# A change to a kernel

A Trainium2 kernel in Tile for eight cores. Each change is traced through the code before it is run; then its result is given, and at the end why.

## The inputs

From the reference program:

~~~python
kernel_name = 'mk_conv_preact_d1_conv_nchw384_9683d1'
_drawn_inputs = setup_float32
def setup_float32(seed: int = 0):
    np.random.seed(seed)
    _w = jnp.asarray
    def _rec_inputs():
        import jax
        import jax.numpy as jnp
        _gk = jax.random.key(0)
        x = -0.0002221 + 1 * jax.random.normal(jax.random.fold_in(_gk, 1), (16, 384, 64, 64), jnp.float32)
        return x
    x = _rec_inputs()
    def _L0_conv_setup():
        import jax, jax.numpy as jnp
        import numpy as np
        DIM = 384
        HEAD_DIM = 32
        NUM_HEADS = DIM // HEAD_DIM
        DOWN = 2
        EPS = 1e-12
        def conv1x1(x, w, b):
            y = jnp.einsum('oc,bchw->bohw', w, x)
            if b is not None:
                y = y + b[None, :, None, None]
            return y
        key = jax.random.key(0)
        ks = jax.random.split(key, 7)
        s = 1.0 / np.sqrt(DIM)
        x = jax.random.normal(ks[0], (16, DIM, 64, 64), dtype=jnp.float32)
        qk_w = jax.random.normal(ks[1], (2 * DIM, DIM), dtype=jnp.float32) * s
        qk_b = jax.random.normal(ks[2], (2 * DIM,), dtype=jnp.float32) * 0.02
        v_w = jax.random.normal(ks[3], (DIM, DIM), dtype=jnp.float32) * s
        v_b = jax.random.normal(ks[4], (DIM,), dtype=jnp.float32) * 0.02
        proj_w = jax.random.normal(ks[5], (DIM, DIM), dtype=jnp.float32) * s
        proj_b = jax.random.normal(ks[6], (DIM,), dtype=jnp.float32) * 0.02
        temperature = jnp.ones((NUM_HEADS, 1, 1), dtype=jnp.float32)
        return {'x': x, 'qk_w': qk_w, 'qk_b': qk_b, 'v_w': v_w, 'v_b': v_b, 'proj_w': proj_w, 'proj_b': proj_b, 'temperature': temperature}
    _L0_conv_all = _L0_conv_setup()
    _L0_conv_in = {k: v for k, v in _L0_conv_all.items() if k in ('qk_w', 'qk_b', 'v_w', 'v_b', 'proj_w', 'proj_b', 'temperature', )}
    del _L0_conv_all
    return {
        "x": x,
        "L0_conv_qk_w": _L0_conv_in["qk_w"],
        "L0_conv_qk_b": _L0_conv_in["qk_b"],
        "L0_conv_v_w": _L0_conv_in["v_w"],
        "L0_conv_v_b": _L0_conv_in["v_b"],
        "L0_conv_proj_w": _L0_conv_in["proj_w"],
        "L0_conv_proj_b": _L0_conv_in["proj_b"],
        "L0_conv_temperature": _L0_conv_in["temperature"],
    }
def setup_float32(seed=0):
    import zlib
    import numpy as np
    out = dict(_drawn_inputs(seed))
    spreads = {'L0_conv_temperature': (1.0, 0.6)}
    factors = {'L0_conv_qk_w': 36.521, 'L0_conv_qk_b': 64.0, 'L0_conv_v_b': 22.959}
    for name, (base, spread) in spreads.items():
        noise = np.random.default_rng([zlib.crc32(name.encode()), seed]).standard_normal(out[name].shape)
        drawn = base * np.exp(spread * noise) if base else spread * noise
        out[name] = jnp.asarray(drawn.astype(out[name].dtype))
    for name, factor in factors.items():
        out[name] = (out[name] * factor).astype(out[name].dtype)
    return out
def setup_inputs():
    return {k: jnp.asarray(v).astype(jnp.bfloat16) for k, v in setup_float32(0).items()}
~~~

## The kernel

This version passes the check below.

~~~python
from concourse import bass, mybir
from concourse.libnrt import ArmIdentity, PhysicalAddress
from concourse.replica_groups import get_dma_mask_from_physical
BF = mybir.dt.bfloat16
F32 = mybir.dt.float32
ALU = mybir.AluOpType
AF = mybir.ActivationFunctionType
AX = mybir.AxisListType
ET = mybir.EngineType
C = 384
KC = 3
UPX = 1024
NU = 4
NB = 2
NPIX = 4096
NDS = 1024
FLOOR = (1e-12 / 32.0) ** 2
def input_shard_spec():
    return {"x": (("core_a", "core_b", "hbm"), None, None, None)}
def _arm_table():
    table = {}
    for k in range(512):
        arm = ArmIdentity(k, n=512)
        table[(arm.node_id_4, arm.logical)] = arm.pa
    return table
def kernel(tc, ins, outs):
    nc = tc.nc
    out = outs[0]
    x = ins["x"]
    qk_w, qk_b = ins["L0_conv_qk_w"], ins["L0_conv_qk_b"]
    v_w, v_b = ins["L0_conv_v_w"], ins["L0_conv_v_b"]
    p_w, p_b = ins["L0_conv_proj_w"], ins["L0_conv_proj_b"]
    temp = ins["L0_conv_temperature"]
    phys = _arm_table()
    xv = x.rearrange("b (k p) h w -> b p k (h w)", p=128)
    ov = out.rearrange("b (k p) h w -> b p k (h w)", p=128)
    with (
        tc.sbuf_pool(name="persist", bufs=1) as pp,
        tc.sbuf_pool(name="work", bufs=1) as wp,
        tc.sbuf_pool(name="recvp", bufs=1) as rp,
        tc.psum_pool(name="ps", bufs=1) as psp,
        nc.allow_non_contiguous_dma(reason="small vectors"),
    ):
        recv = [
            [rp.tile([128, 2, KC, 512], BF, name=f"recv_{s}_{j}") for j in range(2)]
            for s in range(1, 8)
        ]
        def ps(name, tag, shape=(128, 512), dt=F32):
            return psp.tile(list(shape), dt, name=name, tag=tag, bufs=1)
        with tc.collective(
            replica_groups=[list(range(8))],
            shared_outs=[t[:] for r in recv for t in r],
            sems=16,
        ) as cc:
            arrive = [[cc.sems[2 * (s - 1) + j] for j in range(2)] for s in range(1, 8)]
            credit = cc.sems[14:16]
            pieces = []
            first_tile = pp.tile([128, 2, KC, 256], BF, name="x_first")
            for b in range(NB):
                cuts = [256, 256, 512] if b == 0 else []
                cuts += [UPX] * ((NPIX - sum(cuts)) // UPX)
                px, row = 0, []
                for j, n in enumerate(cuts):
                    h = min(n, 512)
                    if n == 256:
                        t = first_tile[:, j : j + 1]
                    else:
                        t = pp.tile([128, n // h, KC, h], BF, name=f"x_{b}_{j}")[:]
                    row.append((t, px, n))
                    px += n
                pieces.append(row)
            def halves(b):
                out_ = []
                for t, px, n in pieces[b]:
                    h = min(n, 512)
                    out_ += [(t[:, j], px + j * h, h) for j in range(n // h)]
                return out_
            wqk = pp.tile([128, 6, C], BF, name="wqk")
            wv = pp.tile([128, KC, C], BF, name="wv")
            pw = pp.tile([128, KC, C], BF, name="pw")
            bcol = pp.tile([128, 2 * KC], BF, name="bcol")
            vbc = pp.tile([128, KC], BF, name="vbc")
            pbc = pp.tile([128, KC], BF, name="pbc")
            tcol = pp.tile([128, KC], BF, name="tcol")
            def load_x(b):
                for ap, px, n in sorted(halves(b), key=lambda h: (h[2] == 256, h[1])):
                    nc.sync.dma_start(out=ap, in_=xv[b][:, :, px : px + n])
            load_x(0)
            nc.sync.dma_start(out=wqk[:], in_=qk_w.rearrange("(t p) c -> p t c", p=128))
            nc.sync.dma_start(out=bcol[:], in_=qk_b.rearrange("(k p) -> p k", p=128))
            tv = temp.rearrange("(b g) i j -> g (b i j)", g=4)
            for g in range(4):
                nc.sync.dma_start(
                    out=tcol[32 * g : 32 * g + 32, :],
                    in_=tv[g : g + 1, :].broadcast_to([32, KC]),
                )
            nc.sync.dma_start(out=pw[:], in_=p_w.rearrange("(t p) c -> p t c", p=128))
            nc.sync.dma_start(out=wv[:], in_=v_w.rearrange("(t p) c -> p t c", p=128))
            nc.sync.dma_start(out=vbc[:], in_=v_b.rearrange("(k p) -> p k", p=128))
            nc.sync.dma_start(out=pbc[:], in_=p_b.rearrange("(k p) -> p k", p=128))
            load_x(1)
            ident = pp.tile([128, 128], BF, name="ident")
            indt = pp.tile([128, KC, 32], F32, name="indt")
            indTt = pp.tile([128, C], F32, name="indTt")
            gst = [pp.tile([128, 4], F32, name=f"gs{b}") for b in range(NB)]
            first_y = pp.tile([128, 2, KC, 256], BF, name="y_first")
            ones = pp.tile([128, 512], BF, name="ones")
            negs = pp.tile([128, 128], BF, name="negs")
            xT = pp.tile([128, 2 * NU, 400], BF, name="xT")
            adiag = pp.tile([128, KC, 128], BF, name="adiag")
            wqkT = [pp.tile([128, KC, C], BF, name=f"ws{q}") for q in range(2)]
            T01 = [pp.tile([128, KC, 2, 9], F32, name=f"T{b}") for b in range(NB)]
            trow = pp.tile([128, 2 * C], BF, name="trow")
            t2 = pp.tile([128, C], BF, name="t2")
            indb = pp.tile([128, 32], BF, name="indb")
            onesf = pp.tile([128, 1], F32, name="onesf")
            nc.scalar.preload_act_table_set("natural_log_exp_and_others")
            nc.vector.memset(ones[:], 1.0)
            nc.vector.memset(negs[:], -1.0 / NDS)
            for b in range(NB):
                nc.vector.memset(T01[b][:], 0.0)
                nc.vector.memset(gst[b][:], 0.0)
            nc.vector.memset(xT[:, :, C : C + 1], 1.0)
            nc.vector.memset(adiag[:], 0.0)
            nc.vector.memset(trow[:], 0.0)
            nc.vector.memset(t2[:], 0.0)
            nc.vector.memset(onesf[:], 1.0 / (12 * NPIX))
            nc.gpsimd.memset(ident[:], 0.0)
            nc.gpsimd.affine_select(
                out=ident[:], in_=ident[:], compare_op=ALU.not_equal, fill=1.0,
                base=0, pattern=[[-1, 128]], channel_multiplier=1,
            )
            tcs = pp.tile([128, KC], F32, name="tcs")
            def make_indicators():
                nc.gpsimd.memset(indt[:], 1.0 / (12 * NPIX))
                nc.gpsimd.affine_select(
                    out=indt[:], in_=indt[:], compare_op=ALU.is_ge, fill=0.0,
                    base=0, pattern=[[128, KC], [-12, 32]], channel_multiplier=1,
                )
                nc.gpsimd.affine_select(
                    out=indt[:], in_=indt[:], compare_op=ALU.is_ge, fill=0.0,
                    base=11, pattern=[[-128, KC], [12, 32]], channel_multiplier=-1,
                )
                nc.gpsimd.tensor_scalar(indb[:], indt[:, 2, :], 12.0 * NPIX, None, ALU.mult)
            def make_indicators_t():
                nc.gpsimd.memset(indTt[:], 1.0)
                nc.gpsimd.affine_select(
                    out=indTt[:], in_=indTt[:], compare_op=ALU.is_ge, fill=0.0,
                    base=0, pattern=[[1, C]], channel_multiplier=-12,
                )
                nc.gpsimd.affine_select(
                    out=indTt[:], in_=indTt[:], compare_op=ALU.is_ge, fill=0.0,
                    base=11, pattern=[[-1, C]], channel_multiplier=12,
                )
            def warm(n, tag, cols=512):
                t = ps("warm", tag)
                for _ in range(n):
                    nc.tensor.matmul(
                        t[:, 0:cols], lhsT=ones[:, 0:128], rhs=ones[:, 0:cols], start=True, stop=True
                    )
            def copy(eng, out_, in_):
                if eng is nc.scalar:
                    nc.scalar.copy(out_, in_)
                else:
                    eng.tensor_copy(out_, in_)
            def batch(b):
                first = b == 0
                sml = nc.gpsimd if first else nc.vector
                V = nc.vector
                T = T01[b]
                hv = halves(b)
                spans = [[] for _ in range(2 * NU)]
                for ap, px, n in hv:
                    spans[px // 512].append((ap, px % 512, n))
                G = [ps(f"G{k}", f"A{k}") for k in range(KC)]
                srow = ps("srow", "C0")
                rows = [
                    wp.tile([128, KC, 256], BF, name=f"rows{i}", tag="rows", bufs=3)
                    for i in range(2 * NU)
                ]
                tps, sqs = {}, {}
                last = 2 * NU - 1
                if first:
                    sqp = ps("sqp", "D1")
                proc = [*range(1, 2 * NU), 0] if first else [*range(2 * NU)]
                def square(i, k):
                    on_pool = first and k == 2 and i < last
                    on_act = (k < 2 and (i, k) != (4, 1)) or not first
                    tag = "sq" if on_pool else ("junka" if on_act else "junkv")
                    junk = wp.tile([128, 512], BF, name=tag, tag=tag, bufs=2 if on_pool else 1)
                    for j, (ap, off, n) in enumerate(spans[proc[i]]):
                        src, dst = ap[:, k, :], junk[:, off : off + n]
                        acc = T[:, k, 1, i + j : i + j + 1]
                        if on_pool:
                            nc.gpsimd.tensor_tensor(dst, src, src, ALU.mult)
                            sqs[i] = junk
                        elif on_act:
                            nc.scalar.activation(dst, src, AF.Square, accum_out=acc)
                        else:
                            V.scalar_tensor_tensor(
                                out=dst, in0=src, scalar=1.0, in1=src,
                                op0=ALU.mult, op1=ALU.mult, accum_out=acc,
                            )
                def square_sum(i):
                    for j in range(4):
                        nc.tensor.matmul(
                            sqp[:, 0:32], lhsT=sqs[i][:, j * 128 : j * 128 + 128], rhs=indb[:],
                            start=(i == 0 and j == 0), stop=(i == last - 1 and j == 3),
                        )
                def row_add(i):
                    for j, (ap, off, n) in enumerate(spans[proc[i]]):
                        rv = ap.rearrange("p k (r a w) -> p k r a w", a=2, w=64)
                        for k in range(KC):
                            dst = rows[i][:, k, off // 2 : (off + n) // 2].rearrange(
                                "p (r w) -> p r w", w=64
                            )
                            if i < last:
                                V.tensor_tensor(dst, rv[:, k, :, 0], rv[:, k, :, 1], ALU.add)
                            else:
                                V.scalar_tensor_tensor(
                                    out=dst, in0=rv[:, k, :, 0], scalar=1.0, in1=rv[:, k, :, 1],
                                    op0=ALU.mult, op1=ALU.add, accum_out=T[:, k, 0, 1 + j : 2 + j],
                                )
                def transp(i):
                    tp = tps[i] = ps(f"tp{i}", f"B{i % 2}")
                    for k in range(KC):
                        v = rows[i][:, k, :].rearrange("p (w e) -> p e w", e=2)
                        for j in range(2):
                            nc.tensor.matmul(
                                tp[:, k * 128 : (k + 1) * 128], lhsT=v[:, j], rhs=ident[:],
                                start=(j == 0), stop=(j == 1),
                            )
                def gram(i):
                    st, sp = i == 0, i >= 2 * NU - 2
                    skip = i == 2 * NU - 1
                    for k in range(KC):
                        nc.tensor.matmul(
                            G[k][:, k * 128 : C + 1], lhsT=xT[:, i, k * 128 : (k + 1) * 128],
                            rhs=xT[:, i, k * 128 : C + 1], start=st, stop=sp, skip_group_check=skip,
                        )
                    nc.tensor.matmul(
                        srow[:, 0:C], lhsT=negs[:], rhs=xT[:, i, 0:C], start=st, stop=skip
                    )
                wT = [None] * KC
                def w_transpose(k):
                    wT[k] = ps(f"wT{k}", ("B0", "B1", "D0")[k], (128, 2 * C), BF)
                    for o in range(6):
                        nc.tensor.transpose(
                            wT[k][:, o * 128 : (o + 1) * 128], wqk[:, o, k * 128 : (k + 1) * 128], ident[:]
                        )
                for i in range(2 * NU):
                    row_add(i)
                    transp(i)
                    if i == last:
                        copy(V, xT[:, i - 1, 0:C], tps[i - 1][:, 0:C])
                    for k in range(KC):
                        square(i, k)
                    if 0 < i < last:
                        copy(V, xT[:, i - 1, 0:C], tps[i - 1][:, 0:C])
                    if i > 0:
                        if first:
                            square_sum(i - 1)
                        gram(i - 1)
                if first:
                    make_indicators_t()
                    nc.gpsimd.tensor_scalar(tcs[:], tcol[:], float(2**30), None, ALU.mult)
                copy(nc.scalar, xT[:, last, 0:C], tps[last][:, 0:C])
                for k in range(KC):
                    V.tensor_copy(T[:, k, 0, 0:1], G[k][:, C : C + 1])
                if first:
                    sqc = wp.tile([128, 32], F32, name="sqc", tag="sqc", bufs=1)
                    V.tensor_copy(sqc[:], sqp[:, 0:32])
                gram(last)
                gp = ps("gp", "D1")
                for k in range(KC):
                    nc.tensor.matmul(
                        gp[0:32, 0:18], lhsT=indt[:, k, :],
                        rhs=T[:, k].rearrange("p a b -> p (a b)"),
                        start=(k == 0), stop=(k == KC - 1),
                    )
                if first:
                    nc.tensor.matmul(
                        gp[0:32, 17:18], lhsT=sqc[:], rhs=onesf[:], start=False, stop=True,
                        skip_group_check=True,
                    )
                for k in (2, 0, 1):
                    w_transpose(k)
                sc = wp.tile([128, KC], F32, name="sc", tag="sc", bufs=2)
                for k in range(KC):
                    V.tensor_copy(sc[:, k : k + 1], G[k][:, C : C + 1])
                srow_sb = wp.tile([128, C], F32, name="srow_sb", tag="srow_sb")
                nc.scalar.copy(srow_sb[:], srow[:, 0:C])
                gs = gst[b][0:32]
                V.tensor_reduce(gs[:, 0:2], gp[0:32, 0:18].rearrange("p (a b) -> p a b", a=2), AX.X, ALU.add)
                V.scalar_tensor_tensor(
                    out=gs[:, 2:3], in0=gs[:, 0:1], scalar=gs[:, 0:1], in1=gs[:, 1:2],
                    op0=ALU.mult, op1=ALU.subtract,
                )
                V.tensor_scalar(gs[:, 2:3], gs[:, 2:3], 0.0, 1e-5, ALU.min, ALU.subtract)
                nc.scalar.activation(gs[:, 3:4], gs[:, 2:3], AF.Ln, scale=-1.0)
                nc.scalar.activation(gs[:, 1:2], gs[:, 3:4], AF.Exp, scale=-0.5)
                Gc = wp.tile([128, KC, C], BF, name="Gc", tag="Gc", bufs=1)
                for k in range(KC):
                    V.scalar_tensor_tensor(
                        out=Gc[:, k, k * 128 : C], in0=srow_sb[:, k * 128 : C], scalar=sc[:, k : k + 1],
                        in1=G[k][:, k * 128 : C], op0=ALU.mult, op1=ALU.add,
                    )
                if first:
                    warm(3, "C0", 256)
                low = ps("low", "C0", (128, C), BF)
                nc.tensor.transpose(low[:, 0:128], Gc[:, 0, 128:256], ident[:])
                nc.tensor.transpose(low[:, 128:256], Gc[:, 0, 256:384], ident[:])
                bp = ps("bp", "D1")
                for k in range(KC):
                    nc.tensor.matmul(
                        bp[:, 2 * k : 2 * k + 2],
                        lhsT=indTt[:, k * 128 : (k + 1) * 128], rhs=gst[b][:, 0:2],
                        start=True, stop=True,
                    )
                nc.tensor.transpose(low[:, 256:384], Gc[:, 1, 256:384], ident[:])
                nc.scalar.copy(Gc[:, 1, 0:128], low[:, 0:128])
                nc.scalar.copy(Gc[:, 2, 0:256], low[:, 128:384])
                mr = wp.tile([128, KC, 2], F32, name="mr", tag="mr", bufs=2)
                V.tensor_copy(mr[:], bp[:, 0:6].rearrange("p (k t) -> p k t", t=2))
                ws = wqkT
                def w_scale(eng, part, k):
                    src = wT[k][:, part * C : (part + 1) * C]
                    if eng is nc.scalar:
                        nc.scalar.activation(ws[part][:, k, :], src, AF.Copy, scale=mr[:, k, 1:2])
                    else:
                        V.tensor_scalar(ws[part][:, k, :], src, mr[:, k, 1:2], None, ALU.mult)
                uf = wp.tile([128, KC], F32, name="uf", tag="uf", bufs=2)
                ub = wp.tile([128, KC], BF, name="ub", tag="ub", bufs=2)
                sml.tensor_scalar(uf[:], sc[:], 1.0 / NPIX, None, ALU.mult)
                V.tensor_tensor(ub[:], uf[:], mr[:, :, 0], ALU.subtract)
                w_scale(nc.scalar, 1, 0)
                w_scale(V, 1, 1)
                w_scale(nc.scalar, 1, 2)
                w_scale(V, 0, 1)
                w_scale(V, 0, 0)
                w_scale(nc.scalar, 0, 2)
                nm = wp.tile([128, KC, 2], BF, name="nm", tag="nm", bufs=2)
                nf = wp.tile([128, KC], F32, name="nf", tag="nf", bufs=2)
                sml.tensor_scalar(nf[:], mr[:, :, 0], -1.0, None, ALU.mult)
                sml.tensor_copy(nm[:, :, 0], nf[:])
                sml.tensor_tensor(nm[:, :, 1], nf[:], nm[:, :, 0], ALU.subtract)
                H = [wp.tile([128, KC, C], BF, name=f"H{p}", tag=f"H{p}", bufs=1) for p in range(2)]
                E = [wp.tile([128, KC, C], BF, name=f"E{p}", tag=f"E{p}", bufs=1) for p in range(2)]
                hp = [None, None]
                def h_one(part, k, c):
                    nc.tensor.matmul(
                        hp[part][c][:, 0:C], lhsT=Gc[:, k, c * 128 : (c + 1) * 128],
                        rhs=ws[part][:, k, :], start=(k == 0), stop=(k == KC - 1),
                    )
                def h_col(part, c):
                    for k in range(KC):
                        h_one(part, k, c)
                def h_mm(part, tags):
                    hp[part] = [ps(f"H{part}{c}", tags[c]) for c in range(KC)]
                    for k in range(KC):
                        for c in range(KC):
                            h_one(part, k, c)
                def h_evac(part, c, eng):
                    if eng is nc.scalar:
                        nc.scalar.activation(H[part][:, c, :], hp[part][c][:, 0:C], AF.Copy, scale=1.0 / 16384)
                    else:
                        V.tensor_scalar(H[part][:, c, :], hp[part][c][:, 0:C], 1.0 / 16384, None, ALU.mult)
                def e_mul(part, c):
                    V.tensor_tensor(E[part][:, c, :], H[part][:, c, :], ws[part][:, c, :], ALU.mult)
                h_mm(1, ("A0", "A1", "A2"))
                tp = ps("tcol", "D1")
                for j in range(2 * KC):
                    part, d = divmod(j, KC)
                    for k in range(KC):
                        nc.tensor.matmul(
                            tp[:, j : j + 1], lhsT=ws[part][:, k, d * 128 : (d + 1) * 128],
                            rhs=ub[:, k : k + 1], start=(k == 0), stop=(k == KC - 1),
                        )
                tc_b = wp.tile([128, 2 * KC], BF, name="tc_b", tag="tc_b", bufs=1)
                tq2 = wp.tile([128, KC], F32, name="tq2", tag="tq2", bufs=1)
                V.tensor_tensor(tc_b[:], tp[:, 0 : 2 * KC], bcol[:], ALU.add)
                for c in range(KC):
                    h_evac(1, c, nc.scalar)
                    e_mul(1, c)
                hp[0] = [ps(f"H0{c}", ("B0", "B1", "D0")[c]) for c in range(KC)]
                h_col(0, 0)
                trp = [None, None]
                for part in (1, 0):
                    trp[part] = ps(f"trow{part}", ("C0", "D1")[part])
                    for d in range(KC):
                        j = part * KC + d
                        nc.tensor.matmul(
                            trp[part][0:1, d * 128 : (d + 1) * 128], lhsT=tc_b[:, j : j + 1], rhs=ident[:],
                            start=True, stop=True,
                        )
                h_col(0, 1)
                h_col(0, 2)
                nc.scalar.copy(trow[0:1, C : 2 * C], trp[1][0:1, 0:C])
                V.tensor_tensor(t2[0:1, :], trow[0:1, C : 2 * C], trow[0:1, C : 2 * C], ALU.mult)
                V.tensor_tensor(tq2[:], tc_b[:, 0:KC], tc_b[:, 0:KC], ALU.mult)
                h_evac(0, 0, nc.scalar)
                e_mul(0, 0)
                h_evac(0, 1, nc.scalar)
                e_mul(0, 1)
                h_evac(0, 2, nc.scalar)
                e_mul(0, 2)
                nc.scalar.copy(trow[0:1, 0:C], trp[0][0:1, 0:C])
                nn = ps("nn", "C0")
                t2k = t2[:].rearrange("p (d g e) -> p d g e", d=KC, g=4)
                for g in range(4):
                    gsl = slice(32 * g, 32 * g + 32)
                    for k in range(KC):
                        ev = E[1][:, k, :].rearrange("p (d g e) -> p d g e", d=KC, g=4)
                        nc.tensor.matmul(
                            nn[gsl, 0:96], lhsT=ones[:, 0:32], rhs=ev[:, :, g], start=(k == 0), stop=False,
                        )
                    nc.tensor.matmul(
                        nn[gsl, 0:96], lhsT=ones[:, 0:32], rhs=t2k[:, :, g], start=False, stop=True,
                    )
                for d in range(KC):
                    for k in range(KC):
                        nc.tensor.matmul(
                            nn[:, 96 + d : 97 + d], lhsT=E[0][:, k, d * 128 : (d + 1) * 128],
                            rhs=ones[:, 0:1], start=(k == 0), stop=(k == KC - 1),
                        )
                S = ps("S", "D1")
                for g in range(4):
                    gsl = slice(32 * g, 32 * g + 32)
                    for d in range(KC):
                        hs = slice(d * 128 + 32 * g, d * 128 + 32 * g + 32)
                        for k in range(KC):
                            nc.tensor.matmul(
                                S[gsl, 32 * d : 32 * d + 32], lhsT=ws[0][:, k, hs],
                                rhs=H[1][:, k, hs], start=(k == 0), stop=False,
                            )
                        nc.tensor.matmul(
                            S[gsl, 32 * d : 32 * d + 32], lhsT=trow[:, hs],
                            rhs=trow[:, C + hs.start : C + hs.stop], start=False, stop=True,
                        )
                pTp = [ps(f"pT{k}", f"A{k}", (128, C), BF) for k in range(KC)]
                for k in range(KC):
                    for o in range(KC):
                        nc.tensor.transpose(
                            pTp[k][:, o * 128 : (o + 1) * 128], pw[:, o, k * 128 : (k + 1) * 128], ident[:]
                        )
                if first:
                    warm(6, "B0", 512)
                nrm = wp.tile([128, 99], F32, name="nrm", tag="nrm", bufs=1)
                V.tensor_scalar(nrm[:, 0:96], nn[:, 0:96], FLOOR, None, ALU.max)
                V.tensor_tensor(nrm[:, 96:99], nn[:, 96:99], tq2[:], ALU.add)
                V.tensor_scalar(nrm[:, 96:99], nrm[:, 96:99], FLOOR, None, ALU.max)
                nc.scalar.activation(nrm[:], nrm[:], AF.Ln, scale=float(2**30))
                nc.scalar.activation(nrm[:], nrm[:], AF.Exp, scale=-0.5)
                L = wp.tile([128, KC, 32], F32, name="L", tag="L", bufs=1)
                rq = wp.tile([128, KC], F32, name="rq", tag="rq", bufs=1)
                def bc(t):
                    return t[:].unsqueeze(2).broadcast_to([128, KC, 32])
                def flat(t):
                    return t[:].rearrange("p d e -> p (d e)")
                V.tensor_tensor(rq[:], tcs[:], nrm[:, 96:99], ALU.mult)
                V.tensor_tensor(flat(L), S[:, 0:96], nrm[:, 0:96], ALU.mult)
                V.tensor_tensor(L[:], L[:], bc(rq), ALU.mult)
                mx = wp.tile([128, KC], F32, name="mx", tag="mx", bufs=1)
                V.tensor_reduce(mx[:], L[:], AX.X, ALU.max)
                V.tensor_tensor(L[:], L[:], bc(mx), ALU.subtract)
                nc.scalar.activation(L[:], L[:], AF.Exp)
                for g in range(4):
                    gsl = slice(32 * g, 32 * g + 32)
                    copy(nc.scalar if g >= 2 or not first else nc.gpsimd, adiag[gsl, :, gsl], L[gsl])
                sm = wp.tile([128, KC], F32, name="sm", tag="sm", bufs=1)
                V.tensor_reduce(sm[:], L[:], AX.X, ALU.add)
                rs = wp.tile([128, KC], F32, name="rs", tag="rs", bufs=1)
                V.reciprocal(rs[:], sm[:])
                pTs = wp.tile([128, KC, C], BF, name="pTs", tag="pTs", bufs=1)
                for e in range(KC):
                    if e == 1:
                        nc.scalar.activation(pTs[:, e, :], pTp[e][:], AF.Copy, scale=rs[:, e : e + 1])
                    else:
                        V.tensor_scalar(pTs[:, e, :], pTp[e][:], rs[:, e : e + 1], None, ALU.mult)
                PA = wp.tile([128, KC, C], BF, name="PA", tag="PA", bufs=1)
                pap = [ps(f"PA{e}", ("B0", "B1", "D0")[e]) for e in range(KC)]
                for e in range(KC):
                    nc.tensor.matmul(pap[e][:, 0:C], lhsT=adiag[:, e, :], rhs=pTs[:, e, :], start=True, stop=True)
                copy(nc.scalar, PA[:, 0, :], pap[0][:, 0:C])
                copy(V, PA[:, 1, :], pap[1][:, 0:C])
                copy(nc.scalar, PA[:, 2, :], pap[2][:, 0:C])
                weff = wp.tile([128, KC, C], BF, name="weff", tag="weff", bufs=1)
                wep = [ps(f"We{c}", ("A0", "A1", "A2")[c]) for c in range(KC)]
                for c in range(KC):
                    for e in range(KC):
                        nc.tensor.matmul(
                            wep[c][:, 0:C], lhsT=wv[:, e, c * 128 : (c + 1) * 128], rhs=PA[:, e, :],
                            start=(e == 0), stop=(e == KC - 1),
                        )
                def w_evac(eng, c, lo, hi):
                    if eng is nc.scalar:
                        nc.scalar.activation(weff[:, c, lo:hi], wep[c][:, lo:hi], AF.Copy, scale=mr[:, c, 1:2])
                    else:
                        V.tensor_scalar(weff[:, c, lo:hi], wep[c][:, lo:hi], mr[:, c, 1:2], None, ALU.mult)
                w_evac(V, 0, 0, C)
                w_evac(nc.scalar, 1, 0, C)
                w_evac(V, 2, 0, C)
                bps = ps("bps", "C0")
                for o in range(KC):
                    osl = slice(o * 128, (o + 1) * 128)
                    for e in range(KC):
                        nc.tensor.matmul(
                            bps[:, o : o + 1], lhsT=PA[:, e, osl], rhs=vbc[:, e : e + 1],
                            start=(e == 0), stop=(e == KC - 1),
                        )
                for o in range(KC):
                    for c in range(KC):
                        nc.tensor.matmul(
                            bps[:, 4 + 2 * o : 6 + 2 * o], lhsT=weff[:, c, o * 128 : (o + 1) * 128],
                            rhs=nm[:, c, :], start=(c == 0), stop=(c == KC - 1),
                        )
                bo = wp.tile([128, KC], F32, name="bo", tag="bo", bufs=2)
                V.tensor_tensor(bo[:], bps[:, 0:KC], pbc[:], ALU.add)
                for j in range(2):
                    V.tensor_tensor(
                        bo[:], bo[:], bps[:, 4:10].rearrange("p (o j) -> p o j", j=2)[:, :, j], ALU.add
                    )
                for j, (ap, px, n) in enumerate(hv):
                    tags = (("B0", "B1", "D0"), ("A0", "A1", "A2"))[j % 2]
                    pt = [ps(f"o{o}", tags[o]) for o in range(KC)]
                    order = [(c, o) for c in range(KC) for o in range(KC)]
                    res = ap
                    if n == 256:
                        order = [(c, o) for o, c in order]
                        res = first_y[:, j]
                    for c, o in order:
                            nc.tensor.matmul(
                                pt[o][:, 0:n], lhsT=weff[:, c, o * 128 : (o + 1) * 128],
                                rhs=ap[:, c, :], start=(c == 0), stop=(c == KC - 1),
                            )
                    for o in range(KC):
                        V.scalar_tensor_tensor(
                            out=res[:, o, :], in0=pt[o][:, 0:n], scalar=bo[:, o : o + 1],
                            in1=ap[:, o, :], op0=ALU.add, op1=ALU.add,
                        )
            with tc.manual_schedule(engines={ET.PE, ET.Activation, ET.DVE, ET.Pool}):
                warm(6, "D1")
                make_indicators()
                batch(0)
                batch(1)
            rounds = [
                (b, first_y[:, px // 256 : px // 256 + 1] if n == 256 else t, px, n)
                for b in range(NB) for t, px, n in pieces[b]
            ]
            nr = len(rounds)
            with tc.manual_schedule(engines={ET.SP, ET.Pool}):
                for arm in tc.SwitchCoreId([ET.Pool, ET.SP]):
                    r = arm.logical % 8
                    base = arm.logical - r
                    if r == 0:
                        cc.wait_entry_barrier(synchronizes=[t[:] for q in recv for t in q])
                        def store(i, px, n, src):
                            h = min(n, 512)
                            for j in range(n // h):
                                lo = px + j * h
                                nc.sync.dma_start(out=ov[i][:, :, lo : lo + h], in_=src[:, j])
                        def own(k):
                            b, t, px, n = rounds[k]
                            store(b, px, n, t)
                        def landing(s, k):
                            n = rounds[k][3]
                            h = min(n, 512)
                            flat = recv[s - 1][k % 2][:].rearrange("p h k w -> p (h k w)")
                            return flat[:, 0 : KC * n].rearrange("p (h k w) -> p h k w", k=KC, w=h)
                        own(0)
                        own(1)
                        pending = []
                        def give_credit():
                            k, s = pending.pop(0)
                            peer = phys[(arm.node_id_4, base + s)]
                            mask = get_dma_mask_from_physical(arm.pa.phys, peer.phys)
                            cc.remote_sem_update(
                                credit[k % 2], pid=peer.pnc, routing_id=peer.rid,
                                dma_engine_mask=mask & -mask, release=[recv[s - 1][k % 2][:]],
                            )
                        for k, (b, t, px, n) in enumerate(rounds):
                            if k >= 2:
                                own(k)
                            for s in range(1, 8):
                                peer = phys[(arm.node_id_4, base + s)]
                                slot = recv[s - 1][k % 2]
                                n_in = get_dma_mask_from_physical(peer.phys, arm.pa.phys).bit_count()
                                cc.wait_inc(arrive[s - 1][k % 2], n_in, acquire=[slot[:]])
                                store(2 * s + b, px, n, landing(s, k))
                                if k + 2 < nr:
                                    pending.append((k, s))
                                if len(pending) > 3 or (pending and k + 2 >= nr):
                                    give_credit()
                        while pending:
                            give_credit()
                    else:
                        root = phys[(arm.node_id_4, base)]
                        mask = get_dma_mask_from_physical(arm.pa.phys, root.phys)
                        for k, (b, t, px, n) in enumerate(rounds):
                            if k >= 2:
                                cc.wait_inc(credit[k % 2], 1, acquire=[], block_collective=True)
                            cc.remote_dma(
                                recv[r - 1][k % 2][:].rearrange("p h k w -> p (h k w)")[:, 0 : KC * n],
                                t.rearrange("p h k w -> p (h k w)"),
                                remote_sem=arrive[r - 1][k % 2],
                                pid=root.pnc, routing_id=root.rid, dma_engine_mask=mask,
                            )
~~~

## The check

Each version is built for the chip and then run in the instruction-level simulator with its race detector on. The run must end, and the outputs must be finite and agree with the reference within bounds. A version can fail by a data race, a semaphore race, a deadlock, NaN or inf, wrong values, a read of memory that it has not written, or a refusal by the build. The simulator fills memory that was never written with NaN and refuses most reads of bytes that still belong to an earlier tile. Tile gives a tile its slot at its first write; tiles of one tag take their slots in the order in which the code first writes them, while other ready work may be reordered; a deadlock over slots is found when the kernel is built.

## Change 1, to the kernel above

~~~diff
--- before.py
+++ after.py
@@ -142,6 +142,7 @@
                     base=11, pattern=[[-128, KC], [12, 32]], channel_multiplier=-1,
                 )
                 nc.gpsimd.tensor_scalar(indb[:], indt[:, 2, :], 12.0 * NPIX, None, ALU.mult)
+            pbf = pp.tile([128, KC], F32, name="pbf")
             def make_indicators_t():
                 nc.gpsimd.memset(indTt[:], 1.0)
                 nc.gpsimd.affine_select(
@@ -264,6 +265,7 @@
                 if first:
                     make_indicators_t()
                     nc.gpsimd.tensor_scalar(tcs[:], tcol[:], float(2**30), None, ALU.mult)
+                    nc.gpsimd.tensor_copy(pbf[:], pbc[:])
                 copy(nc.scalar, xT[:, last, 0:C], tps[last][:, 0:C])
                 for k in range(KC):
                     V.tensor_copy(T[:, k, 0, 0:1], G[k][:, C : C + 1])
@@ -305,11 +307,6 @@
                         out=Gc[:, k, k * 128 : C], in0=srow_sb[:, k * 128 : C], scalar=sc[:, k : k + 1],
                         in1=G[k][:, k * 128 : C], op0=ALU.mult, op1=ALU.add,
                     )
-                if first:
-                    warm(3, "C0", 256)
-                low = ps("low", "C0", (128, C), BF)
-                nc.tensor.transpose(low[:, 0:128], Gc[:, 0, 128:256], ident[:])
-                nc.tensor.transpose(low[:, 128:256], Gc[:, 0, 256:384], ident[:])
                 bp = ps("bp", "D1")
                 for k in range(KC):
                     nc.tensor.matmul(
@@ -317,6 +314,9 @@
                         lhsT=indTt[:, k * 128 : (k + 1) * 128], rhs=gst[b][:, 0:2],
                         start=True, stop=True,
                     )
+                low = ps("low", "C0", (128, C), BF)
+                nc.tensor.transpose(low[:, 0:128], Gc[:, 0, 128:256], ident[:])
+                nc.tensor.transpose(low[:, 128:256], Gc[:, 0, 256:384], ident[:])
                 nc.tensor.transpose(low[:, 256:384], Gc[:, 1, 256:384], ident[:])
                 nc.scalar.copy(Gc[:, 1, 0:128], low[:, 0:128])
                 nc.scalar.copy(Gc[:, 2, 0:256], low[:, 128:384])
@@ -335,10 +335,22 @@
                 V.tensor_tensor(ub[:], uf[:], mr[:, :, 0], ALU.subtract)
                 w_scale(nc.scalar, 1, 0)
                 w_scale(V, 1, 1)
-                w_scale(nc.scalar, 1, 2)
+                w_scale(V, 1, 2)
                 w_scale(V, 0, 1)
-                w_scale(V, 0, 0)
-                w_scale(nc.scalar, 0, 2)
+                w_scale(nc.scalar, 0, 0)
+                w_scale(V, 0, 2)
+                if first:
+                    wvp = [ps("wvT0", "D1", (128, 2 * C), BF), ps("wvT1", "C0", (128, C), BF)]
+                    wvs = wp.tile([128, KC, C], BF, name="wvs", tag="wvs", bufs=1)
+                    wvsrc = [wvp[0][:, 0:C], wvp[0][:, C : 2 * C], wvp[1][:, 0:C]]
+                    for c in range(KC):
+                        for e in range(KC):
+                            nc.tensor.transpose(
+                                wvsrc[c][:, e * 128 : (e + 1) * 128], wv[:, e, c * 128 : (c + 1) * 128], ident[:]
+                            )
+                    for c in range(2):
+                        V.tensor_scalar(wvs[:, c, :], wvsrc[c], mr[:, c, 1:2], None, ALU.mult)
+                    nc.scalar.activation(wvs[:, 2, :], wvsrc[2], AF.Copy, scale=mr[:, 2, 1:2])
                 nm = wp.tile([128, KC, 2], BF, name="nm", tag="nm", bufs=2)
                 nf = wp.tile([128, KC], F32, name="nf", tag="nf", bufs=2)
                 sml.tensor_scalar(nf[:], mr[:, :, 0], -1.0, None, ALU.mult)
@@ -386,7 +398,7 @@
                 h_col(0, 0)
                 trp = [None, None]
                 for part in (1, 0):
-                    trp[part] = ps(f"trow{part}", ("C0", "D1")[part])
+                    trp[part] = ps(f"trow{part}", ("A0", "A1")[part])
                     for d in range(KC):
                         j = part * KC + d
                         nc.tensor.matmul(
@@ -396,15 +408,17 @@
                 h_col(0, 1)
                 h_col(0, 2)
                 nc.scalar.copy(trow[0:1, C : 2 * C], trp[1][0:1, 0:C])
+                nc.scalar.copy(trow[0:1, 0:C], trp[0][0:1, 0:C])
                 V.tensor_tensor(t2[0:1, :], trow[0:1, C : 2 * C], trow[0:1, C : 2 * C], ALU.mult)
                 V.tensor_tensor(tq2[:], tc_b[:, 0:KC], tc_b[:, 0:KC], ALU.mult)
                 h_evac(0, 0, nc.scalar)
                 e_mul(0, 0)
                 h_evac(0, 1, nc.scalar)
                 e_mul(0, 1)
-                h_evac(0, 2, nc.scalar)
-                e_mul(0, 2)
-                nc.scalar.copy(trow[0:1, 0:C], trp[0][0:1, 0:C])
+                V.scalar_tensor_tensor(
+                    out=E[0][:, 2, :], in0=hp[0][2][:, 0:C], scalar=1.0 / 16384, in1=ws[0][:, 2, :],
+                    op0=ALU.mult, op1=ALU.mult,
+                )
                 nn = ps("nn", "C0")
                 t2k = t2[:].rearrange("p (d g e) -> p d g e", d=KC, g=4)
                 for g in range(4):
@@ -444,22 +458,53 @@
                             pTp[k][:, o * 128 : (o + 1) * 128], pw[:, o, k * 128 : (k + 1) * 128], ident[:]
                         )
                 if first:
-                    warm(6, "B0", 512)
+                    bvp = ps("bvp", "C0")
+                    for e in range(KC):
+                        for c in range(KC):
+                            nc.tensor.matmul(
+                                bvp[:, 2 * e : 2 * e + 2], lhsT=wvs[:, c, e * 128 : (e + 1) * 128],
+                                rhs=nm[:, c, :], start=(c == 0), stop=(c == KC - 1),
+                            )
+                    vfirst = wp.tile([128, 2, KC, 256], BF, name="vfirst", tag="vfirst", bufs=1)
+                    vp = []
+                    for q in range(2):
+                        for e in range(KC):
+                            t = ps(f"v{q}{e}", ("B0", "B1", "D0")[e])
+                            vp.append(t)
+                            for c in range(KC):
+                                nc.tensor.matmul(
+                                    t[:, 0:256], lhsT=wvs[:, c, e * 128 : (e + 1) * 128],
+                                    rhs=first_tile[:, q, c, :], start=(c == 0), stop=(c == KC - 1),
+                                )
                 nrm = wp.tile([128, 99], F32, name="nrm", tag="nrm", bufs=1)
                 V.tensor_scalar(nrm[:, 0:96], nn[:, 0:96], FLOOR, None, ALU.max)
                 V.tensor_tensor(nrm[:, 96:99], nn[:, 96:99], tq2[:], ALU.add)
                 V.tensor_scalar(nrm[:, 96:99], nrm[:, 96:99], FLOOR, None, ALU.max)
-                nc.scalar.activation(nrm[:], nrm[:], AF.Ln, scale=float(2**30))
-                nc.scalar.activation(nrm[:], nrm[:], AF.Exp, scale=-0.5)
+                for lo, hi in ((0, 96), (96, 99)):
+                    nc.scalar.activation(nrm[:, lo:hi], nrm[:, lo:hi], AF.Ln, scale=float(2**30))
+                    nc.scalar.activation(nrm[:, lo:hi], nrm[:, lo:hi], AF.Exp, scale=-0.5)
                 L = wp.tile([128, KC, 32], F32, name="L", tag="L", bufs=1)
                 rq = wp.tile([128, KC], F32, name="rq", tag="rq", bufs=1)
                 def bc(t):
                     return t[:].unsqueeze(2).broadcast_to([128, KC, 32])
                 def flat(t):
                     return t[:].rearrange("p d e -> p (d e)")
+                V.tensor_tensor(flat(L), S[:, 0:96], nrm[:, 0:96], ALU.mult)
                 V.tensor_tensor(rq[:], tcs[:], nrm[:, 96:99], ALU.mult)
-                V.tensor_tensor(flat(L), S[:, 0:96], nrm[:, 0:96], ALU.mult)
                 V.tensor_tensor(L[:], L[:], bc(rq), ALU.mult)
+                if first:
+                    bv = wp.tile([128, KC], F32, name="bv", tag="bv", bufs=1)
+                    for j in range(2):
+                        V.tensor_tensor(
+                            bv[:], vbc[:] if j == 0 else bv[:],
+                            bvp[:, 0:6].rearrange("p (e j) -> p e j", j=2)[:, :, j], ALU.add,
+                        )
+                    def v_evac(q):
+                        for e in range(KC):
+                            nc.scalar.activation(
+                                vfirst[:, q, e, :], vp[q * KC + e][:, 0:256], AF.Identity, bias=bv[:, e : e + 1]
+                            )
+                    v_evac(0)
                 mx = wp.tile([128, KC], F32, name="mx", tag="mx", bufs=1)
                 V.tensor_reduce(mx[:], L[:], AX.X, ALU.max)
                 V.tensor_tensor(L[:], L[:], bc(mx), ALU.subtract)
@@ -472,18 +517,33 @@
                 rs = wp.tile([128, KC], F32, name="rs", tag="rs", bufs=1)
                 V.reciprocal(rs[:], sm[:])
                 pTs = wp.tile([128, KC, C], BF, name="pTs", tag="pTs", bufs=1)
+                if first:
+                    v_evac(1)
                 for e in range(KC):
-                    if e == 1:
+                    if e == 1 and not first:
                         nc.scalar.activation(pTs[:, e, :], pTp[e][:], AF.Copy, scale=rs[:, e : e + 1])
                     else:
                         V.tensor_scalar(pTs[:, e, :], pTp[e][:], rs[:, e : e + 1], None, ALU.mult)
                 PA = wp.tile([128, KC, C], BF, name="PA", tag="PA", bufs=1)
-                pap = [ps(f"PA{e}", ("B0", "B1", "D0")[e]) for e in range(KC)]
+                pap = [ps(f"PA{e}", ("C0", "D1", "B0")[e]) for e in range(KC)]
                 for e in range(KC):
                     nc.tensor.matmul(pap[e][:, 0:C], lhsT=adiag[:, e, :], rhs=pTs[:, e, :], start=True, stop=True)
                 copy(nc.scalar, PA[:, 0, :], pap[0][:, 0:C])
                 copy(V, PA[:, 1, :], pap[1][:, 0:C])
                 copy(nc.scalar, PA[:, 2, :], pap[2][:, 0:C])
+                if first:
+                    for q in range(2):
+                        pt = [ps(f"y{q}{o}", ("B0", "B1", "D0")[o]) for o in range(KC)]
+                        for o in range(KC):
+                            for e in range(KC):
+                                nc.tensor.matmul(
+                                    pt[o][:, 0:256], lhsT=PA[:, e, o * 128 : (o + 1) * 128],
+                                    rhs=vfirst[:, q, e, :], start=(e == 0), stop=(e == KC - 1),
+                                )
+                            V.scalar_tensor_tensor(
+                                out=first_y[:, q, o, :], in0=pt[o][:, 0:256], scalar=pbf[:, o : o + 1],
+                                in1=first_tile[:, q, o, :], op0=ALU.add, op1=ALU.add,
+                            )
                 weff = wp.tile([128, KC, C], BF, name="weff", tag="weff", bufs=1)
                 wep = [ps(f"We{c}", ("A0", "A1", "A2")[c]) for c in range(KC)]
                 for c in range(KC):
@@ -521,21 +581,19 @@
                         bo[:], bo[:], bps[:, 4:10].rearrange("p (o j) -> p o j", j=2)[:, :, j], ALU.add
                     )
                 for j, (ap, px, n) in enumerate(hv):
+                    if n == 256:
+                        continue
                     tags = (("B0", "B1", "D0"), ("A0", "A1", "A2"))[j % 2]
                     pt = [ps(f"o{o}", tags[o]) for o in range(KC)]
-                    order = [(c, o) for c in range(KC) for o in range(KC)]
-                    res = ap
-                    if n == 256:
-                        order = [(c, o) for o, c in order]
-                        res = first_y[:, j]
-                    for c, o in order:
+                    for c in range(KC):
+                        for o in range(KC):
                             nc.tensor.matmul(
                                 pt[o][:, 0:n], lhsT=weff[:, c, o * 128 : (o + 1) * 128],
                                 rhs=ap[:, c, :], start=(c == 0), stop=(c == KC - 1),
                             )
                     for o in range(KC):
                         V.scalar_tensor_tensor(
-                            out=res[:, o, :], in0=pt[o][:, 0:n], scalar=bo[:, o : o + 1],
+                            out=ap[:, o, :], in0=pt[o][:, 0:n], scalar=bo[:, o : o + 1],
                             in1=ap[:, o, :], op0=ALU.add, op1=ALU.add,
                         )
             with tc.manual_schedule(engines={ET.PE, ET.Activation, ET.DVE, ET.Pool}):
~~~

### Trace

1. The hunks, in diff order:
 - New `pbf` [128,3] F32 in `pp`, filled on Pool from `pbc` after `tcs`.
 - `warm(3,"C0")` goes; the first two `low` transposes (C0) move behind `bp` (D1).
 - `w_scale` engines are reassigned.
 - New `wvT0` (D1), `wvT1` (C0) and SBUF `wvs`.
 - `trow1`/`trow0` move from D1/C0 to A1/A0, and the `trow[0:1, 0:C]` copy moves earlier.
 - `H[0][:,2]` goes; a fused op writes `E[0][:,2]`.
 - `warm(6,"B0")` is replaced by `bvp` (C0) and six `v` tiles (B0, B1, D0 twice).
 - Ln/Exp are split in two; `bv`, `v_evac` and `vfirst` are new.
 - `pap` moves to C0, D1, B0; `y` tiles (B0, B1, D0) write `first_y`.
 - The final loop skips n == 256.

2. `pbf`: `nc.gpsimd.tensor_copy(pbf[:], pbc[:])` is SBUF to SBUF, legal on Pool. `pbc` is written by a DMA queued before the batches, so the tracked dependency orders the copy. The reader is the `first_y` op, much later.

3. `bp` before `low`. `bp` takes D1 once `gp` is read by `V.tensor_reduce` and `sqc` is consumed. Its rhs `gst` needs the ACT Exp. ACT runs the `srow_sb` copy, Ln, Exp, then the copies from `low`. Could PE wait on `bp` while ACT waits on `low`? Exp precedes the `low` copies on ACT, so PE advances. The removed `warm` had no reader, so nothing that is read is lost with it.

4. `w_scale`: six calls cover (part,k) = (1,0),(1,1),(1,2),(0,1),(0,0),(0,2), each once. `wT[0]` is read by ACT, `wT[1]` and `wT[2]` by DVE.

5. wv transposes. `wvp[0]` is 768 bf16 = 1536 B and `wvp[1]` 768 B, each within a 2 KiB bank. D1: `bp` is read by the `mr` copy, earlier on DVE. C0: `low` is read by two ACT copies, earlier. c=0 uses columns 0:384, c=1 384:768, c=2 the second tile; nine transposes fill all three. `wv[:, e, c*128...]` is v_w[e block, c block], so each result has input channel c on partitions and output e on columns, which suits the scale `mr[:, c, 1:2]`. These bf16 transposes never accumulate, so bank bits do no harm. `tcol` then takes D1 after the DVE reads of c=0,1, which precede `tc_b`.

6. `trow` tiles. A1 and A0 held `H11` and `H10`, evacuated by `h_evac(1, c, nc.scalar)` earlier on ACT. Both copies now follow `h_evac(1,2)`. PE writes `trow1` and `trow0` before `h_col(0,1)`, so ACT waits only on earlier PE work. `pT0` and `pT1` take A0 and A1 afterwards, with both copies ahead of them in the code. `nn` takes C0 after the ACT read of `wvT1`; `S` takes D1 after `tc_b`.

7. Is `H[0][:,2]` still read anywhere? `S` uses `H[1]`, and `nn` uses `E[0]`. Only the dropped `e_mul(0, 2)` read it. The fused op has one PSUM tensor (`hp[0][2]`) and one SBUF tensor, within VectorE's limit of one PSUM tensor input, and keeps the 1/16384 factor.

8. `bvp` takes C0 although the readers of `nn` stand later in the code. Can that lock? PE at `bvp` waits for `V.tensor_scalar(nrm[:, 0:96], nn...)` and the `nn[:, 96:99]` add. Those need the `nn` matmuls and `tq2`, all earlier work. DVE's queue before them holds `e_mul` and the fused op, fed by `h_col`, also earlier on PE. No chain leads back to `bvp`. A slot is given at first write and released by all accessors, so PE stalls and then proceeds.

9. `v` tiles: `v00,v01,v02` take B0, B1, D0 after `H00`, `H01` (ACT) and `H02` (DVE fused op). `v10` needs B0 again, so it waits for `v_evac(0)`, printed later. `v_evac(0)` on ACT follows Ln/Exp (fed by `nn`) and needs `bv`. `bv` on DVE follows the L products (fed by `S`, earlier on PE) and needs `bvp`, earlier than `v10`. The graph is acyclic. `v_evac(1)` reads q=1 tiles after the L Exp and adiag copies, which need DVE's `mx` and subtract; neither needs `v1e`. How `manual_schedule` treats order across engines is not printed; per-engine order gives no cycle.

10. `bvp` values: for e = 0,1,2, columns 2e:2e+2 get three accumulating matmuls, each group finished before the next start, so a start clearing the bank's bits loses nothing. Columns 0:6 are all written before `bv`. `nm` is written by Pool from `mr`, before in code, and holds −mean as high and low parts. Thus `bv` = v_b + wvs^T(−mean); j=0 writes `bv` from `vbc`, j=1 adds the other column.

11. `AF.Identity` with pointer bias: the Trainium skill's ScalarE page lists identity as a filler in every set, so the Ln/Exp set need not give wrong results. `vfirst` has q=0,1 and e=0..2 all written before the y matmuls.

12. `pap`: C0 after `bvp` is read (`bv`), or `nn` read in batch 1; D1 after `S`; B0 after `v10` by `v_evac(1)`, or `H00` in batch 1. In batch 0 `y00` takes B0 after the ACT copy of `PA[:,2]`, `y01` takes B1 after `v11`, `y02` takes D0 after `v12`; q=1 waits for the q=0 DVE reads already printed. `We` takes A0..A2 after the three `pTs` reads, `bps` C0 after the PA0 copy.

13. Value of y: PA^T(wvs^T(x−mean)+v_b)+p_b+x equals the old weff form by associativity: weff[c,o] = rstd_c·Σ_e wv[e,c]·PA[e,o]. `first_tile` is never overwritten. The added bf16 rounding of v resembles that of the former `weff`. Both halves q=0,1 of `first_y` are written, matching rounds 0 and 1.

14. Final loop: j=0,1 skipped; j=2 takes B0, B1, D0 after `y1*`; j=3 takes the A tags after `We*`; batch 1 has no 256 pieces. `ap` is again the output, as `res` was.

15. Space: `pp` plus `recv` come to about 165.8 kB and `work` to about 35.6 kB with the new 5.4 kB, near 201.4 kB of about 212,800 B. Margin is over 11 kB. Rounds, credits and receive buffers are unchanged.

16. The riskiest new access is the q=1 `v` tile reusing B0 before the printed read of q=0. It is closed by `v_evac(0)` needing the q=0 tiles, `nn`, `S` and `bvp`, all issued earlier on PE. No fault was met; the forecast is a pass, with residual doubt about the scheduler's treatment of these late-read slots.

Verdict before the run: it passes the check (chance of passing: 83 in 100).

### Result

The version passed the check.

## Why change 1 passed

A near version deadlocked:

~~~text
concourse.bass_interp.DeadlockException: Deadlock detected!
Tile PA0_754 (needed by I-757, InstMatmult from kernel.py::528) is waiting for a slot of tag 'B0' of pool 'ps' (bufs=1); all of that tag's slots are held by v10_706.
If the tiles on a line above must be live at the same time, raise bufs= for their tag or give some of them another tag.
Core 0, ins I-758, InstMatmult from kernel.py::528 deadlocked waiting for instruction I-757, InstMatmult from kernel.py::528 to start in instruction I-758
Core 0, ins I-759, InstMatmult from kernel.py::528 deadlocked waiting for instruction I-758, InstMatmult from kernel.py::528 to start in instruction I-759
[cut]
~~~

From that version to this one:

~~~diff
--- before.py
+++ after.py
@@ -518,11 +518,13 @@
                 V.reciprocal(rs[:], sm[:])
                 pTs = wp.tile([128, KC, C], BF, name="pTs", tag="pTs", bufs=1)
+                if first:
+                    v_evac(1)
                 for e in range(KC):
-                    if e == 1:
+                    if e == 1 and not first:
                         nc.scalar.activation(pTs[:, e, :], pTp[e][:], AF.Copy, scale=rs[:, e : e + 1])
                     else:
                         V.tensor_scalar(pTs[:, e, :], pTp[e][:], rs[:, e : e + 1], None, ALU.mult)
                 PA = wp.tile([128, KC, C], BF, name="PA", tag="PA", bufs=1)
-                pap = [ps(f"PA{e}", ("B0", "B1", "D0")[e]) for e in range(KC)]
+                pap = [ps(f"PA{e}", ("C0", "D1", "B0")[e]) for e in range(KC)]
                 for e in range(KC):
                     nc.tensor.matmul(pap[e][:, 0:C], lhsT=adiag[:, e, :], rhs=pTs[:, e, :], start=True, stop=True)
@@ -531,5 +533,4 @@
                 copy(nc.scalar, PA[:, 2, :], pap[2][:, 0:C])
                 if first:
-                    v_evac(1)
                     for q in range(2):
                         pt = [ps(f"y{q}{o}", ("B0", "B1", "D0")[o]) for o in range(KC)]
~~~

The weak point is `B0`, a tag with one slot. In the first batch `v10` takes it, and only `v_evac(1)` on ACT reads `v10` and so frees the slot. `PA2` wants `B0` next, and ACT must copy `PA0` and `PA2` out.

The near version gave `PA0` the tag `B0` and placed `v_evac(1)` after `copy(nc.scalar, PA[:, 0, :], pap[0][:, 0:C])`. PE's `PA0` matmul then waited for `v10`'s slot, `v_evac(1)` stood behind that copy on ACT, and the copy waited for the matmul. The message names this: `PA0_754` waits for tag `B0`, held by `v10_706`.

Here `v_evac(1)` stands before every `PA` copy. What precedes it on ACT, `v_evac(0)`, the `L` Exp and the `adiag` copies, needs nothing from `PA0`, `PA1` or `PA2`. So `B0` comes free without waiting for any `PA` tile, and `PA2` can take it. The tags `C0` and `D1` also spare `PA0` and `PA1` that wait. By the code, the retag alone would leave the same ring through `PA2` (not run).

The deciding rule, from the check's description, the message and the code's `manual_schedule`: with `bufs=1` the old tile's last reader must not stand, in its engine's order, behind work that needs the new tile.

On a chip. No chip run of this version is shown, and a pass in the simulator leaves that open.

The trace in hindsight. The forecast was right. Step 12 decided it: "B0 after `v10` by `v_evac(1)`", together with step 9, which lists what stands before `v_evac(1)` on ACT. Step 16 put the greatest risk one reuse earlier, at `v10` after `v00`; the near run broke at the reuse after `v10`. Recounted: `wvT0` 1536 B, `wvT1` 768 B, the new `wvs` and `vfirst` 5376 B together (`bv` adds 12 B), and a margin above 11 kB. The result settles the doubt in steps 9 and 16 about late-read slots under `manual_schedule`, for this order only. Step 9 rested on builder behaviour that is not printed.

To carry over. When a change adds PSUM tiles on single-slot tags inside a manually scheduled block, find for each reuse the old tile's last reader and check that neither it nor anything before it on its engine needs the new tile, anything computed from it, or anything that stands behind the new tile's first write on the writing engine.
